# A change to a kernel

A Trainium2 kernel in raw Bass. Each change is traced through the code before it is run; then its result is given, and at the end why.

## The inputs

From the reference program:

~~~python
kernel_name = 'mk_adj_resnorm_d2_adj_r2_f76ee5'
~~~

The reference program's inputs, by name, type and shape:

~~~text
x: float32 [16, 512, 128]
adj: float32 [16, 512, 512]
nodemask: float32 [16, 512]
L0_gnn_weight: float32 [5, 128, 128]
L0_gnn_w_ih: float32 [384, 128]
L0_gnn_w_hh: float32 [384, 128]
L0_gnn_b_ih: float32 [384]
L0_gnn_b_hh: float32 [384]
L1_gnn_W1: float32 [5, 128, 256]
L1_gnn_b1: float32 [5, 256]
L1_gnn_W2: float32 [5, 256, 128]
L1_gnn_b2: float32 [5, 128]
L1_gnn_fusion_w: float32 [5]
~~~

## The kernel

This version passes the check below. Parts that the changes do not touch are left out, as marked.

~~~python
from contextlib import ExitStack
from math import e as EULER
import concourse.bass as bass
from concourse import mybir
ALU = mybir.AluOpType
ACT = mybir.ActivationFunctionType
AX_X = mybir.AxisListType.X
F32 = mybir.dt.float32
F16 = mybir.dt.float16
F8 = mybir.dt.float8e4
U32 = mybir.dt.uint32
P = 128
B, N, D = 16, 512, 128
L = 5
NI = N // P
K = B * L
GROUPS = [list(range(25)), [0, 1, 2, 3, 4, 5, 6, 7, 8], [0, 9, 10, 11, 12, 13, 14],
          [6, 7, 8, 12, 13, 14], [3, 4, 5, 9, 10, 11]]
G = len(GROUPS)
HID = 256
NH = HID // P
Q = 4
S = P // Q
NC = B // Q
EPS = 1e-5
WARM_UP = 6
WSCALE = 1024.0
# ... lines 28 to 44 left out
LAYER = [GRAPH[:t].count(g) for t, g in enumerate(GRAPH)]
# ... lines 46 to 63 left out
TAIL = NC - 1
SLOT = [Q * sum(len(m) for m in GROUPS[1:g]) for g in range(1, G + 1)]
# ... lines 66 to 71 left out
BATCH_EA = {n: i + 1 for i, n in enumerate(("selt", "A01", "A2", "B0a", "B0b", "B1a", "B1b", "Sa", "Sb",
                                            "Ta", "Tb", "Db"))}
BATCH_GP = {n: i + 1 for i, n in enumerate(("zero", "sel", "ge", "le", "br", "bda", "row"))}
EARLY = K - 2
assert E0 == Q * TAIL
COLS_OF = [slice(S if t >= K - Q else 0, N) for t in range(K)]
# ... lines 78 to 83 stand in the diff
    for name, at in BATCH_AT.items():
        if at == (k, half):
            return name
# ... lines 87 to 95 left out
def graph_net_kernel(nc, x, adj, nodemask, weight, w_ih, w_hh, b_ih, b_hh, W1, b1, W2, b2, fusion_w, out):
    ctx = ExitStack()
    with ctx:
        def sb(name, shape, dt):
            return ctx.enter_context(nc.sbuf_tensor(name, shape, dt))
        def pb(name, shape):
            return ctx.enter_context(nc.psum_tensor(name, shape, F32))
        def sem(name):
            return ctx.enter_context(nc.semaphore(name))
# ... lines 105 to 111 left out
        AG = sb("AG", [P, 2, 2, N], F16)
        Y = sb("Y", [P, 4, NI, D], F32)
# ... lines 114 to 118 left out
        WC = sb("WC", [P, L, 2, 3, D], F16)
# ... lines 120 to 122 left out
        IDF = sb("IDF", [P, P], F32)
        I32 = sb("I32", [P, S], F32)
        rows_m, rows_i, rows_h, rows_1 = 0, B * NI, B * NI + 3, B * NI + 6
        ROWS = sb("ROWS", [rows_1 + G * NH, P], F32)
# ... lines 127 to 134 left out
        MV = sb("MV", [P, 4 + NC, NI, 2], F32)
        VE = sb("VE", [P, 4 + NC, NI + 1], F32)
        RS = sb("RS", [P, 4 + NC, NI + 1], F32)
# ... lines 138 to 143 stand in the diff
        CMT = sb("CMT", [P, G, S], F32)
        FW = sb("FW", [P, G], F32)
        FX = sb("FX", [P, G], F32)
        EC = sb("EC", [P, G], F32)
        FS = sb("FS", [P, 4], F32)
        MS = sb("MS", [P, G], F32)
        DEG = sb("DEG", [P, 3, G * NC], F32)
# ... lines 151 to 157 stand in the diff
        ZO = sb("ZO", [P, D], F32)
        scr = BD[:, :, :, :, :].rearrange("p g c q s -> p (g c q s)")
        WI = scr[:, 0:3 * D].rearrange("p (g e) -> p g e", g=3)
# ... lines 161 to 175 left out
        pZ = pb("pZ", [P, N])
# ... lines 177 to 189 left out
        AGE = as_flat[:, 7 * D:8 * D].bitcast(F16).rearrange("p (h q n) -> p h q n", h=2, q=Q)
# ... lines 191 to 203 left out
        GM = as_part(848, PACK)
        BR = as_part(976, PACK)
# ... lines 206 to 210 left out
        LAST_BANKS = [pA2[:, 1, :], pC, pA2[:, 0, :], pC, pA2[:, 1, :], pR, pZ]
        LAST_PARTS = [slice(0, 3), slice(3, G)]
# ... lines 213 to 225 left out
        ld_g = sem("ld_g")
        st_y = [sem(f"st_y{i}") for i in range(4)]
        st_z = sem("st_z")
# ... lines 229 to 249 left out
        b2_v = sem("b2_v")
        chain = sem("chain")
        deg_v = sem("deg_v")
        BD_STEPS = 4 + Q
        bd_p = sem("bd_p")
# ... lines 255 to 266 left out
        z_mm = sem("z_mm")
        in_mm = sem("in_mm")
        sig_r = sem("sig_r")
        sig_z = sem("sig_z")
# ... lines 271 to 281 left out
        f_ym = sem("f_ym")
        f_y = sem("f_y")
        f_st = sem("f_st")
# ... lines 285 to 290 stand in the diff
        f_on = sem("f_on")
        f_dn = sem("f_dn")
        f_dv = sem("f_dv")
        c_mm = sem("c_mm")
        c_ea = sem("c_ea")
# ... lines 296 to 303 left out
        z_v = sem("z_v")
        z_p = sem("z_p")
        z_o = sem("z_o")
# ... lines 307 to 325 left out
        def _(sp):
            def load_x(b):
                if b >= 3:
                    sp.wait_ge(nat_lo, b - 2)
                    sp.wait_ge(x_t, b - 2)
                sp.dma_start(XS[:, b % 3, :, :], x[b, :, :].rearrange("(i p) d -> p i d", p=P)).then_inc(ld_x[b % 3], 16)
            def load_a(b):
                sp.dma_start(AS[:, b % 3, :, :], adj[b, :, :].rearrange("(i p) n -> p i n", p=P)).then_inc(ld_a[b % 3], 16)
            def transpose(t):
                b = GRAPH[t]
                if LAYER[t] == 0:
                    sp.wait_ge(nat_lo, b + 1)
# ... lines 338 to 340 left out
                else:
                    sp.wait_ge(ag_mm, t - 1)
                    if LAYER[t - 2] == 0 and t >= 4:
                        sp.wait_ge(turn[t % 2], 16 * ((t - 2) // 2))
                    sp.wait_ge(h_lo, KEPT[PREV[t]])
# ... lines 346 to 348 left out
            def turn_back(b):
                sp.wait_ge(h_lo, KEPT[FINAL[b]])
                if b < 4:
                    sp.wait_ge(bd_p, BD_STEPS - 1)
                else:
                    sp.wait_ge(st_y[b % 4], 32 * (b // 4))
# ... lines 355 to 368 stand in the diff
            sp.dma_start(WHS, w_hh.rearrange("(g c) d -> c g d", c=P)).then_inc(ld_wh, 16)
            sp.dma_start(WI, w_ih.rearrange("(g c) d -> c g d", c=P)).then_inc(ld_wi, 16)
            sp.dma_start(WL[:, 0, :], weight[0, :, :]).then_inc(ld_wi, 16)
            for i in range(NI):
                sp.dma_start(AS[:, 0, i, :], adj[0, i * P:(i + 1) * P, :]).then_inc(ld_a0[i], 16)
            sp.wait_ge(ld_wi, 32)
# ... lines 375 to 379 left out
            sp.dma_start(WL[:, 1:L, :], weight[1:L, :, :].rearrange("l d e -> d l e")).then_inc(ld_wl, 16)
# ... lines 381 to 387 left out
                        store_y(b)
            for b in range(B - 4):
                if FINAL[b] + SCALED[b] + 5 >= K:
# ... lines 391 to 401 stand in the diff
            g_.memset(IDF[:, :], 0.0).then_inc(ident, 1)
            pool.wait_ge(ident, 1)
            g_.affine_select(out=IDF[:, :], in_=IDF[:, :], compare_op=ALU.not_equal, fill=1.0,
                             base=0, pattern=[[-1, P]], channel_multiplier=1).then_inc(ident, 1)
# ... lines 406 to 411 stand in the diff
                for run in runs_of(members):
                    last = g_.memset(CM[:, g, run[0]:run[-1] + 1], 1.0)
            last.then_inc(masks0, 1)
# ... lines 415 to 419 left out
            def first_state(t):
# ... lines 421 to 426 left out
                g_.tensor_tensor(H[:, b, :], HT[:, b, 0, :], HT[:, b, 1, :], ALU.add).then_inc(hm, 1)
            def kept_share(k):
# ... lines 429 to 433 left out
                pool.wait_ge(sig_z, k + 1)
                cs = COLS_OF[k]
                g_.tensor_tensor(ZH[:, cs], Z[:, cs], H[:, b, cs], ALU.mult).then_inc(zh_p, 1)
            def halves(b):
# ... lines 438 to 440 left out
                g_.tensor_tensor(YM[:, :, :], y_halves(b)[:, 0], y_halves(b)[:, 1], ALU.add).then_inc(f_sum, 1)
# ... lines 442 to 445 left out
            def residual(b):
                pool.wait_ge(f_ym, b + 1)
                if b >= 4:
                    pool.wait_ge(st_y[b % 4], 32 * (b // 4))
                pool.wait_ge(ld_xr[b % 3], 16 * (b // 3 + 1))
                g_.tensor_tensor(Y[:, b % 4, :, :], YM[:, :, :], XR[:, b % 3, :, :], ALU.add).then_inc(f_y, 1)
            def inverse_root(b):
                w = b % 4
                if b >= 4:
                    pool.wait_ge(f_on, b - 3)
                if b < E0:
                    pool.wait_ge(f_mv, b + 1)
                    g_.tensor_scalar(VE[:, w, 0:NI], MV[:, w, :, 1], 1.0 + EPS, EPS * EPS, ALU.mult, ALU.add)
                    g_.tensor_scalar(VE[:, w, NI:NI + 1], MV[:, w, 0:1, 1], EPS, None, ALU.add).then_inc(f_sc, 1)
                    pool.wait_ge(f_sc, 3 * b + 1)
                    g_.tensor_tensor(RS[:, w, :], VE[:, w, :], NHALF[:, 0:NI + 1], ALU.pow).then_inc(f_sc, 1)
                    pool.wait_ge(f_sc, 3 * b + 2)
                    g_.tensor_tensor(VE[:, w, 0:NI], MV[:, w, :, 0], RS[:, w, 0:NI], ALU.mult)
                    g_.tensor_tensor(VE[:, w, NI:NI + 1], MV[:, w, 0:1, 0], RS[:, w, NI:NI + 1], ALU.mult).then_inc(f_sc, 1)
                    pool.wait_ge(f_sc, 3 * b + 3)
                    g_.tensor_scalar(NB[:, w, :], VE[:, w, :], -1.0, None, ALU.mult).then_inc(f_nb, 1)
# ... lines 467 to 475 stand in the diff
            def prepare_batch(k):
                at = [sum(len(m) for m in GROUPS[1:g]) for g in range(1, G + 1)]
                if k == 55:
# ... lines 479 to 496 left out
                elif 59 <= k < 61:
# ... lines 498 to 503 left out
                    if g == G - 1:
                        last.then_inc(g_gp, 1)
                        pool.wait_ge(g_gp, BATCH_GP["bda"])
                        rows = BD[:, 0, 0:TAIL, :, 0:len(GROUPS[0])].rearrange("p c q n -> p (c q) n")
                        g_.tensor_scalar(rows, rows, IDF[:, BIAS_ROW:BIAS_ROW + 1], None, ALU.add).then_inc(g_gp, 1)
                elif k == 57:
                    for g in range(1, G):
                        part = GM[:, SLOT[g - 1]:SLOT[g]]
# ... lines 512 to 515 left out
                    for g in range(1, G):
                        part = GM[:, SLOT[g - 1]:SLOT[g]]
# ... lines 518 to 520 left out
                    for g in range(1, G):
                        part = BR[:, SLOT[g - 1]:SLOT[g]]
# ... lines 523 to 526 left out
            def early_messages(k):
# ... lines 528 to 531 left out
                g_.tensor_copy(AGE[:, :, GRAPH[k] - E0, :], AG[:, k % 2, :, 0:S]).then_inc(e_ag, 1)
            def early_share():
                pool.wait_ge(e_z, 1)
                g_.tensor_tensor(ZHE.rearrange("p (q n) -> p q n", q=Q), ZE.rearrange("p (q n) -> p q n", q=Q),
                                 HP, ALU.mult).then_inc(e_zh, 1)
            def early_root():
                pool.wait_ge(e_var, 3)
# ... lines 539 to 545 stand in the diff
                last.then_inc(f_dn, 1)
            links = [0]
            def link(ins):
                links[0] += 1
                ins.then_inc(bd_p, 1)
                pool.wait_ge(bd_p, links[0])
            def prepare(k):
                if k == 6:
                    pool.wait_ge(fw_x, 1)
                    g_.tensor_tensor(FW[:, :], EC[:, :], FX[:, :], ALU.pow).then_inc(fw_p, 1)
# ... lines 556 to 559 left out
                elif 8 <= k < 8 + G:
                    g = k - 8
                    if g == 0:
                        pool.wait_ge(ld_c, 16 * Q)
# ... lines 564 to 567 left out
                elif k == 13:
                    pool.wait_ge(cols_v, 2)
                    ins = g_.tensor_tensor(AMF, AMF, I32[:, None, :].to_broadcast([P, G * NC, S]), ALU.add)
# ... lines 571 to 584 left out
                elif 19 <= k < 19 + Q:
                    rows = slice(S * (k - 19), S * (k - 19) + S)
# ... lines 587 to 604 left out
            for k in range(2, K):
# ... lines 606 to 630 left out
                for b in range(B):
                    if k == FINAL[b] + TURNED[b] and b < B - 2:
                        residual(b)
                    if k == FINAL[b] + SCALED[b] - 1 and b < E0:
                        inverse_root(b)
                prepare(k)
# ... lines 637 to 647 stand in the diff
            tr = nc.tensor.transpose
            pe.wait_ge(ident, 2)
            for _ in range(WARM_UP):
                mm(pHN[:, 0:P], IDF[:, :], IDF[:, :], start=True, stop=True)
# ... lines 652 to 656 left out
            def merge(l, bank):
                mm(bank[:, 0:3 * D], WLT[:, l, :], WIT, start=True, stop=True).then_inc(wc_mm, 1)
            def aggregate(k):
# ... lines 660 to 666 left out
                for i in range(NI):
# ... lines 668 to 671 left out
                    for h in range(2):
                        last = mm(pA2[:, k % 2, :], NAT[:, k % 2, h, i, :], A8[:, b, i, :],
                                  start=(h == 0 and i == 0), stop=(h == 1 and i == NI - 1))
                last.then_inc(ag_mm, 1)
            def split_product(bank, w_hi, w_lo, v_hi, v_lo, start, stop):
# ... lines 677 to 683 stand in the diff
                if k < 2:
                    pe.wait_ge(x_hi, k + 1)
                    pe.wait_ge(x_lo, k + 1)
                elif LAYER[k] == 0:
                    pe.wait_ge(turn[k % 2], 16 * (k // 2))
# ... lines 689 to 698 stand in the diff
            def first_gates_of_state():
                hi, lo = HT[:, 0, 0, :], HT[:, 0, 1, :]
# ... lines 701 to 712 left out
                split_product(pZ[:, :], WH[:, 0, 1, :], WH[:, 1, 1, :], hi, lo, True, False)
            def gates_of_messages(k):
                l, cs = LAYER[k], COLS_OF[k]
                ag = [AG[:, k % 2, h, cs] for h in range(2)]
                wc = [[WC[:, l, h, g, :] for g in range(3)] for h in range(2)]
                if k == NEW_LAYER[l]:
# ... lines 719 to 731 stand in the diff
                for i in range(NI):
                    for h in range(2):
                        last = mm(AGC, NAT[:, (K - 1) % 2, h, i, :], A8[:, B - 1, i, 0:S],
                                  start=(h == 0 and i == 0), stop=(h == 1 and i == NI - 1))
                last.then_inc(e_ac, 1)
            def early_gates():
                ht = [HT[:, E0:E0 + Q, h, 0:S] for h in range(2)]
                ag = [AGE[:, h, :, :] for h in range(2)]
                wh = [[WH[:, h, g, :] for g in range(3)] for h in range(2)]
                wc = [[WC[:, L - 1, h, g, :] for g in range(3)] for h in range(2)]
# ... lines 742 to 746 left out
                pe.wait_ge(e_ag, Q - 1)
# ... lines 748 to 752 left out
                product(banks[2], wc, 1, ag, False, True).then_inc(e_mm, 1)
                product(banks[3], wc, 2, ag, True, True).then_inc(e_mm, 1)
            def early_back():
                pe.wait_ge(e_h, 2)
                tr(pA2[:, 0, 0:P], HE, IDF[:, :]).then_inc(e_tr, 1)
            def back(b):
                pe.wait_ge(h_v, FINAL[b] + 1)
                if b == BY_DMA:
                    pe.wait_ge(g_dv, 1)
                if b == E0:
                    pe.wait_ge(g_fu, 2)
                if b == B - 1:
                    pe.wait_ge(t_v, K)
                elif b > BY_DMA:
                    pe.wait_ge(f_ym, b)
                for i in range(NI):
                    last = tr(BACK_BANKS[b][:, i * P:(i + 1) * P], H[:, b, i * P:(i + 1) * P], IDF[:, :])
                last.then_inc(f_mm, 1)
            def conv_a(c, bank):
                pe.wait_ge(ag_lo, K)
                pe.wait_ge(e_x, 1)
# ... lines 774 to 808 stand in the diff
                if stage == "prep":
                    pe.wait_ge(g_gp, BATCH_GP["bda"])
                    pe.wait_ge(ld_g, 64)
                    tr(pC[:, 0:P], SEL, IDF[:, :])
                    tr(pC[:, P:P + G], ROWS[0:G, :], IDF[0:G, 0:G]).then_inc(g_mm, 1)
                    mm(short, SEL, BDA[:, :, P:WIDE], start=True, stop=True).then_inc(g_mm, 1)
                elif stage == "A01":
                    pe.wait_ge(f_x1, 2 * Q)
# ... lines 817 to 821 left out
                elif stage == "A2":
                    pe.wait_ge(f_x1, TAIL * Q)
                    pe.wait_ge(g_ea, BATCH_EA["A01"])
                    mm(pC[:, 0:WIDE], X1[:, 2, :], BDA[:, 2, :], start=True, stop=True).then_inc(g_mm, 1)
                elif stage in ("B0", "B1"):
                    h = int(stage[1])
                    pe.wait_ge(g_ea, BATCH_EA["B0a" if h else "A2"])
                    mm(wide[0], W1S[:, 0, h * P:(h + 1) * P], YTB[:, :, 0:P], start=True, stop=True).then_inc(g_mm, 1)
                    if h == 0:
                        pe.wait_ge(f_ym, E0)
# ... lines 832 to 869 left out
            def between(k):
                if k == 2:
                    pe.wait_ge(ld_wl, 16)
                    pe.wait_ge(cols_v, 1)
                    for l in range(1, L):
                        last = tr(pC[:, (l - 1) * D:l * D], WL[:, l, :], IDF[:, :])
                    last.then_inc(wl_t, 1)
                if 3 <= k < L + 2:
                    l = k - 2
                    if l == 1:
                        pe.wait_ge(wl_v, 1)
                    else:
                        pe.wait_ge(wc_lo, l - 1)
                    merge(l, pF if l % 2 else pC)
            def first_messages():
                pe.wait_ge(ld_r, 16 * 4)
                rows = ROWS.shape[0]
# ... lines 887 to 898 left out
            tr(pIN[:, 3 * D:4 * D], WL[:, 0, :], IDF[:, :]).then_inc(wi_t, 1)
# ... lines 900 to 903 left out
            for k in range(1, K):
# ... lines 905 to 916 left out
                between(k)
                if at := batch_stage(k, 1):
                    batch(at)
                if k == EARLY - 1:
                    early_aggregate()
                    back(E0)
# ... lines 923 to 952 stand in the diff
            conv_sum(range(3, G), FUT)
        @block.scalar
        def _(act):
            fn = nc.scalar.activation
# ... lines 957 to 961 left out
            def load_weights(k):
                if k == 3:
                    act.dma_start(FW[:, :], fusion_w.partition_broadcast(P)).then_inc(ld_f, 16)
                if 4 <= k < 4 + Q:
                    q = k - 4
# ... lines 967 to 973 stand in the diff
                    act.dma_start(W1S[:, :, :], W1.rearrange("g d e -> d g e")).then_inc(ld_g, 16)
                if k == 18:
                    act.dma_start(W2S[:, :, :, :], W2.rearrange("g (j h) e -> h g j e", j=NH)).then_inc(ld_g, 16)
                if k == EARLY - 12:
                    act.wait_ge(a_cast, 2 * (B - 1))
                    act.dma_start(XE, x[E0:E0 + Q, 0:S, :]).then_inc(ld_e, 16)
# ... lines 980 to 989 left out
            def natural_hi(t):
# ... lines 991 to 996 left out
                fn(NAT[:, t % 2, 0, :, :], XS[:, b % 3, :, :], ACT.Copy).then_inc(nat_hi, 1)
# ... lines 998 to 1000 left out
            def merged_hi(l, bank):
                act.wait_ge(wc_mm, l + 1)
                fn(WC[:, l, 0, :, :].rearrange("p g d -> p (g d)"), bank[:, 0:3 * D], ACT.Copy,
                   scale=WSCALE).then_inc(wc_hi, 1)
# ... lines 1005 to 1012 left out
            def reset_gate(k):
# ... lines 1014 to 1016 left out
                cs = COLS_OF[k]
                fn(R[:, cs], pR[:, cs], ACT.Sigmoid, bias=BRZ[:, 0:1], scale=UNSCALE).then_inc(sig_r, 1)
            def update_gate(k):
                act.wait_ge(z_mm, k + 1)
# ... lines 1021 to 1023 left out
                cs = COLS_OF[k]
                fn(Z[:, cs], pZ[:, cs], ACT.Sigmoid, bias=BRZ[:, 1:2], scale=UNSCALE).then_inc(sig_z, 1)
            def new_gate(k):
                act.wait_ge(u_v, k + 1)
                cs = COLS_OF[k]
                fn(pIN[:, cs], T[:, cs], ACT.Tanh, bias=BI[:, 2:3], scale=UNSCALE).then_inc(n_a, 1)
# ... lines 1030 to 1035 left out
            def early_hi():
                act.wait_ge(e_ac, 1)
                fn(AGE[:, 0, Q - 1, :], AGC, ACT.Copy).then_inc(e_hi, 1)
            def early_gate(out, bank, bias, done):
                act.wait_ge(e_mm, 1)
                fn(out, bank, ACT.Sigmoid, bias=bias, scale=UNSCALE).then_inc(done, 1)
            def early_new():
                act.wait_ge(e_t, 2)
# ... lines 1044 to 1050 stand in the diff
                       bias=NB[0:S, w, NI:NI + 1], scale=RS[0:S, w, NI:NI + 1]).then_inc(f_x1, 1)
                    blocks = list(blocks)[1:] + [0]
                for i in blocks:
                    if b < E0 and i == 0:
                        act.wait_ge(f_x1, b + 1)
                    last = fn(Y[:, w, i, :], Y[:, w, i, :], ACT.Identity,
                              bias=NB[:, w, i:i + 1], scale=RS[:, w, i:i + 1])
                last.then_inc(f_on, 1)
            def read_a(c, bank):
                act.wait_ge(c_mm, 1)
                fn(YT[:, :], bank[:, 0:COL[G]], ACT.Copy).then_inc(c_ea, 1)
            def read_b(part, bank):
                act.wait_ge(c_mm, 2 + part)
                act.wait_ge(zero_p, 1)
                groups = LAST_PARTS[part]
                n = COL[groups.stop] - COL[groups.start]
                for g in range(groups.start, groups.stop):
                    for h in range(NH):
                        at = h * n + COL[g] - COL[groups.start]
                        last = fn(H1[:, h, g, :].rearrange("p (q n) -> p q n", n=S)[:, :, 0:ROWS_OF[g]],
# ... lines 1071 to 1076 stand in the diff
                if stage == "prep":
                    act.wait_ge(g_mm, BATCH_MM["selt"])
                    fn(SELT, pC[:, 0:P], ACT.Copy).then_inc(g_ea, 1)
                elif stage == "A01":
                    act.wait_ge(g_mm, BATCH_MM["A01"])
                    fn(YTB[:, 0:2, :].rearrange("p c x -> p (c x)"), pC[:, 0:2 * WIDE], ACT.Copy).then_inc(g_ea, 1)
                elif stage == "A2":
                    act.wait_ge(g_mm, BATCH_MM["A2"])
                    fn(YTB[:, 2, :], pC[:, 0:WIDE], ACT.Copy).then_inc(g_ea, 1)
                elif stage in ("B0", "B1"):
# ... lines 1087 to 1089 left out
                    fn(H1B[:, h, :, 0:P], wide[0], ACT.Relu, bias=B1[:, 0, h:h + 1]).then_inc(g_ea, 1)
# ... lines 1091 to 1094 left out
                elif stage == "S":
# ... lines 1096 to 1098 left out
                    fn(STB[:, :, 0:P].rearrange("p c (q n) -> p c q n", q=Q)[:, :, :, 0:n],
                       wide[0].rearrange("p c (q n) -> p c q n", q=Q)[:, :, :, 0:n], ACT.Copy).then_inc(g_ea, 1)
# ... lines 1101 to 1120 left out
            fn(WH[:, 0, :, :].rearrange("p g d -> p (g d)"), pA2[:, 1, 0:3 * D], ACT.Copy,
               scale=WSCALE).then_inc(wh_hi, 1)
# ... lines 1123 to 1135 left out
            for k in range(1, K):
# ... lines 1137 to 1161 left out
                if k == EARLY + 1:
                    read_a(TAIL, LAST_BANKS[0])
                    read_b(0, LAST_BANKS[1])
                reset_gate(k)
                update_gate(k)
                if k == 1:
# ... lines 1168 to 1173 stand in the diff
                if k == EARLY - 1:
                    early_gate(RE, pRE, BRZ[:, 0:1], e_r)
# ... lines 1176 to 1197 stand in the diff
            links = [0]
            def link(ins):
                links[0] += 1
                ins.then_inc(chain, 1)
                dve.wait_ge(chain, links[0])
# ... lines 1203 to 1224 left out
            def candidate(k):
                cs = COLS_OF[k]
# ... lines 1227 to 1232 left out
            def new_state(k):
                cs = COLS_OF[k]
# ... lines 1235 to 1257 left out
            def early_stats():
# ... lines 1259 to 1267 left out
                v.tensor_scalar(VE[:, 4 + TAIL, 1:2], MV[:, 4 + TAIL, 1:2, 1], EPS, None, ALU.add).then_inc(e_var, 1)
            def early_x():
                dve.wait_ge(e_rs, 1)
                v.tensor_scalar(X1[:, TAIL, :], YE, MV[:, 4 + TAIL, 1, 0:1], RS[:, 4 + TAIL, 1:2],
                                ALU.subtract, ALU.mult).then_inc(e_x, 1)
            def masked(b):
# ... lines 1274 to 1280 left out
                v.tensor_tensor(YM[:, :, :], src, MASK[:, b, :].unsqueeze(2).to_broadcast([P, NI, D]), ALU.mult).then_inc(f_ym, 1)
            def stats_of_rows(b):
                dve.wait_ge(f_y, b + 1)
                for i in range(NI):
                    last = v.bn_stats(ST[:, i, :], Y[:, b % 4, i, :])
                last.then_inc(f_st, 1)
            def variances(b):
                w = b % 4
                dve.wait_ge(f_st, b + 1)
                if b >= 4:
                    dve.wait_ge(f_nb, b - 3)
# ... lines 1292 to 1301 stand in the diff
                stats_of_rows(b)
                variances(b)
            def scales(b):
                w = b % 4
# ... lines 1306 to 1313 stand in the diff
                last.then_inc(f_dv, 1)
            def masked_residual(b):
                dve.wait_ge(f_mm, b - BY_DMA + 1)
                dve.wait_ge(st_y[b % 4], 32 * (b // 4))
# ... lines 1318 to 1323 left out
            def softmax_shift():
                dve.wait_ge(ld_f, 16)
                link(v.tensor_reduce(FS[:, 1:2], FW[:, :], AX_X, ALU.max))
                v.tensor_scalar(FX[:, :], FW[:, :], FS[:, 1:2], None, ALU.subtract).then_inc(fw_x, 1)
# ... lines 1328 to 1332 left out
            def sum_degrees():
# ... lines 1334 to 1337 left out
                link(v.tensor_scalar(DG[1], DG[2], -1.0, 1.0, ALU.mult, ALU.add))
                link(v.transpose(CMT[:, :, :].bitcast(U32).rearrange("p g s -> p (g s)"),
                                 CM[:, :, :].bitcast(U32).rearrange("p g s -> p (g s)")))
                v.tensor_tensor(DG[2].rearrange("p (g c) -> p g c", g=G), DG[1].rearrange("p (g c) -> p g c", g=G),
                                CMT[:, :, 0:1].to_broadcast([P, G, NC]), ALU.mult).then_inc(deg_v, 1)
            def transpose_adjacency():
# ... lines 1344 to 1356 stand in the diff
                    v.tensor_copy(WLT[:, 1:L, :].rearrange("p l d -> p (l d)"), pC[:, :]).then_inc(wl_v, 1)
                if 3 <= k < L + 2:
                    merged_lo(k - 2, pF if (k - 2) % 2 else pC)
                if k == 3:
                    for q in range(Q):
                        v.tensor_copy(ONE[S * q:S * q + S, 1:2], MASK[0:S, E0 + q, 0:1])
# ... lines 1363 to 1367 left out
                elif k == 8:
                    softmax_scale()
                elif k == 14:
                    sum_degrees()
                elif k == 17:
# ... lines 1373 to 1378 stand in the diff
                dve.wait_ge(g_gp, BATCH_GP["br"])
                blocks = BDD[:, :, 0:PACK]
                v.tensor_tensor(blocks, pF[:, 0:TAIL * PACK].rearrange("p (c x) -> p c x", c=TAIL),
                                GM[:, None, :].to_broadcast([P, TAIL, PACK]), ALU.mult)
                v.tensor_scalar(STB[:, :, BIAS_ROW], pC[:, P:P + 1].to_broadcast([P, TAIL]), FW[:, 0:1], None, ALU.mult)
                link(v.tensor_tensor(STB[:, :, WIDE:WIDE + G - 1],
                                     pC[:, None, P + 1:P + G].to_broadcast([P, TAIL, G - 1]),
                                     FW[:, None, 1:G].to_broadcast([P, TAIL, G - 1]), ALU.mult))
                v.tensor_tensor(blocks, blocks, BR[:, None, :].to_broadcast([P, TAIL, PACK]), ALU.add).then_inc(g_dv, 1)
            def batch_first():
                dve.wait_ge(g_mm, BATCH_MM["Da"])
                v.scalar_tensor_tensor(out=FUB[:, :, :], in0=wide[0], scalar=0.0, in1=X1[:, 0:TAIL, :],
                                       op0=ALU.max, op1=ALU.add).then_inc(g_fu, 1)
            def batch_sum():
                dve.wait_ge(g_mm, BATCH_MM["sum"])
                dve.wait_ge(g_fu, 1)
                v.tensor_tensor(FUB[:, :, :], wide[1], FUB[:, :, :], ALU.add).then_inc(g_fu, 1)
# ... lines 1396 to 1404 left out
                v.tensor_scalar(VE[:, 4:4 + TAIL, 0], MV[:, 4:4 + TAIL, 0, 1], EPS, None, ALU.add).then_inc(g_z, 1)
            def batch_normalise():
                dve.wait_ge(g_rs, 1)
                for c in range(TAIL):
                    last = v.tensor_scalar(FUB[:, c, :], FUB[:, c, :], MV[:, 4 + c, 0, 0:1], RS[:, 4 + c, 0:1],
                                           ALU.subtract, ALU.mult)
                last.then_inc(g_zo, 1)
            def stats_z():
                dve.wait_ge(c_mm, 8)
# ... lines 1414 to 1423 stand in the diff
            dve.wait_ge(wh_hi, 1)
            split_lo(WH[:, 0, :, :], WH[:, 1, :, :], pA2[:, 1, :]).then_inc(wh_lo, 1)
# ... lines 1426 to 1433 left out
            v.tensor_scalar(BHN[:, :], BH[:, 2:3], WSCALE, None, ALU.mult).then_inc(cols_v, 1)
# ... lines 1435 to 1440 left out
            for k in range(1, K):
# ... lines 1442 to 1481 left out
                for b in range(B):
                    if k == FINAL[b] + TURNED[b] and b < E0:
                        masked(b)
                    if k == FINAL[b] + TURNED[b] + 1 and b < E0:
                        if b < BY_DMA:
                            stats_of_rows(b)
                        else:
                            stats(b)
                if k == EARLY - 1:
                    early_candidate()
                if k == EARLY:
# ... lines 1493 to 1508 stand in the diff
def kernel(**inputs):
    import numpy as _np
    import concourse.bacc as _bacc
# ... lines 1512 to 1522 left out
~~~

## The check

Each version is built for the chip and then run in the instruction-level simulator with its race detector on. The run must end, and the outputs must be finite and agree with the reference within bounds. A version can fail by a data race, a semaphore race, a deadlock, NaN or inf, wrong values, a read of memory that it has not written, or a refusal by the build. The simulator fills memory that was never written with NaN and refuses most reads of bytes that still belong to an earlier tile.

## Change 1, to the kernel above

~~~diff
--- before.py
+++ after.py
@@ -78,6 +78,7 @@
 ROWS_OF = [S if max(m) >= S // 2 else S // 2 for m in GROUPS]
 BIAS_ROW = len(GROUPS[0])
 assert BIAS_ROW < S
+LAST_BIAS_ROW = P - S + BIAS_ROW
 assert ROWS_OF == [S] + [S // 2] * (G - 1)
 COL = [sum(Q * r for r in ROWS_OF[:g]) for g in range(G + 1)]
 def batch_stage(k, half):
@@ -138,6 +139,8 @@
         NB = sb("NB", [P, 4, NI + 1], F32)
         NHALF = sb("NHALF", [P, G * NC], F32)
         ONE = sb("ONE", [P, 2], F32)
+        EPSC = sb("EPSC", [P, 2], F32)
+        SD = sb("SD", [P, 2, NI + 1], F32)
         BD = sb("BD", [P, G, NC, Q, S], F32)
         X1 = sb("X1", [P, NC, D], F32)
         CM = sb("CM", [P, G, S], F32)
@@ -151,7 +154,7 @@
         DG = [DEG[:, i, :] for i in range(3)]
         W1S = sb("W1S", [P, G, HID], F32)
         W2S = sb("W2S", [P, G, NH, D], F32)
-        B2S = sb("B2S", [P, G, D], F32)
+        BDT = sb("BDT", [P, G, Q, S], F32)
         YT = sb("YT", [P, COL[G]], F32)
         H1 = sb("H1", [P, NH, G, P], F32)
         S2 = sb("S2", [P, G, D], F32)
@@ -285,6 +288,7 @@
         f_mv = sem("f_mv")
         f_var = sem("f_var")
         f_rs = sem("f_rs")
+        f_sd = sem("f_sd")
         f_nb = sem("f_nb")
         f_sc = sem("f_sc")
         f_x1 = sem("f_x1")
@@ -355,14 +359,16 @@
                 sp.dma_start_transpose(y_halves(b).rearrange("p h i d -> p (h i) d"),
                                        HT[:, b, :, :].rearrange("p h n -> p (h n)")).then_inc(back_t[b % 2], 16)
             def store_y(b):
-                sp.wait_ge(f_on, b + 1)
-                if E0 <= b < B - 2:
+                if b < B - 2:
+                    sp.wait_ge(f_on, b + 1)
+                if E0 <= b < B - 1:
                     sp.wait_ge(f_dn, b - E0 + 1)
                 if b >= B - 2:
-                    sp.wait_ge(f_dv, b - B + 3)
+                    sp.wait_ge(f_dv, B - b)
                 sp.dma_start(out[b, S:P, :], Y[S:P, b % 4, 0, :]).then_inc(st_y[b % 4], 16)
-                sp.dma_start(out[b, P:N, :].rearrange("(i p) d -> p i d", p=P),
-                             Y[:, b % 4, 1:NI, :]).then_inc(st_y[b % 4], 16)
+                n = 2 if b == B - 1 else NI
+                sp.dma_start(out[b, P:n * P, :].rearrange("(i p) d -> p i d", p=P),
+                             Y[:, b % 4, 1:n, :]).then_inc(st_y[b % 4], 16)
             def store_z(c):
                 sp.wait_ge(g_zo, 1)
                 sp.dma_start(out[Q * c:Q * c + Q, 0:S, :], FUB[:, c, :]).then_inc(st_z, 16)
@@ -391,11 +397,13 @@
                     store_y(b)
             for c in range(TAIL):
                 store_z(c)
-            for b in range(B - 4, B):
+            for b in (B - 4, B - 3, B - 1, B - 2):
                 store_y(b)
+            sp.wait_ge(z_o, 1)
+            sp.dma_start(out[E0:B, 0:S, :], ZO[:, :]).then_inc(st_z, 16)
             for slot in range(4):
                 sp.wait_ge(st_y[slot], 32 * (B // 4))
-            sp.wait_ge(st_z, 16 * NC)
+            sp.wait_ge(st_z, 16 * (NC + 1))
         @block.gpsimd
         def _(pool):
             g_ = nc.gpsimd
@@ -406,6 +414,8 @@
             g_.memset(ONE[:, :], 1.0).then_inc(consts, 1)
             g_.memset(EC[:, :], EULER)
             g_.memset(NHALF[:, :], -0.5)
+            g_.memset(EPSC[:, 0:1], EPS * EPS)
+            g_.memset(EPSC[:, 1:2], EPS)
             g_.memset(CM[:, :, :], 0.0).then_inc(masks0, 1)
             pool.wait_ge(masks0, 1)
             for g, members in enumerate(GROUPS):
@@ -467,9 +477,6 @@
                     return
                 pool.wait_ge(f_var, b - E0 + 1)
                 g_.tensor_tensor(RS[:, w, 0:NI], VE[:, w, 0:NI], NHALF[:, 0:NI], ALU.pow).then_inc(f_rs, 1)
-            def inverse_root_z():
-                pool.wait_ge(z_v, 3)
-                g_.tensor_tensor(RS[:, 4 + TAIL, 0:1], VE[:, 4 + TAIL, 0:1], NHALF[:, 0:1], ALU.pow).then_inc(z_p, 1)
             def inverse_roots_batch():
                 pool.wait_ge(g_z, 3)
                 g_.tensor_tensor(RS[:, 4:4 + TAIL, 0], VE[:, 4:4 + TAIL, 0], NHALF[:, 0:TAIL], ALU.pow).then_inc(g_rs, 1)
@@ -539,7 +546,6 @@
                 g_.tensor_tensor(RS[:, 4 + TAIL, 1:2], VE[:, 4 + TAIL, 1:2], NHALF[:, 0:1], ALU.pow).then_inc(e_rs, 1)
             def normalise(b, blocks):
                 w = b % 4
-                pool.wait_ge(f_nb, b + 1)
                 for i in blocks:
                     last = g_.tensor_scalar(Y[:, w, i, :], Y[:, w, i, :], MV[:, w, i, 0:1], RS[:, w, i:i + 1],
                                             ALU.subtract, ALU.mult)
@@ -637,11 +643,11 @@
                 prepare_batch(k)
             assert links[0] == BD_STEPS - 1
             residual(B - 2)
+            pool.wait_ge(f_nb, E0 + 2)
             normalise(E0, range(2))
-            inverse_root(B - 2)
-            normalise(E0 + 1, range(2, NI))
-            inverse_root(B - 1)
-            inverse_root_z()
+            normalise(E0 + 1, range(2))
+            pool.wait_ge(f_rs, 3)
+            normalise(B - 2, range(2))
         @block.tensor
         def _(pe):
             mm = nc.tensor.matmul
@@ -677,7 +683,7 @@
                 mm(bank, w_hi, v_hi, start=start, stop=False)
                 mm(bank, w_hi, v_lo, start=False, stop=False)
                 return mm(bank, w_lo, v_hi, start=False, stop=stop)
-            def gates_of_state(k, between=lambda: None):
+            def gates_of_state(k):
                 b = GRAPH[k]
                 cs = COLS_OF[k]
                 ht = [HT[:, b, h, cs] for h in range(2)]
@@ -689,10 +695,11 @@
                 if k > 0:
                     pe.wait_ge(t_v, k)
                 split_product(pHN[:, cs], WH[:, 0, 2, :], WH[:, 1, 2, :], ht[0], ht[1], True, True)
+                if k == K - 1:
+                    conv_b(0, LAST_BANKS[1])
                 if k > 0:
                     pe.wait_ge(sig_r, k)
                 split_product(pR[:, cs], WH[:, 0, 0, :], WH[:, 1, 0, :], ht[0], ht[1], True, False)
-                between()
                 if k > 0:
                     pe.wait_ge(sig_z, k)
                 split_product(pZ[:, cs], WH[:, 0, 1, :], WH[:, 1, 1, :], ht[0], ht[1], True, False)
@@ -719,13 +726,10 @@
                     pe.wait_ge(wc_lo, l + 1)
                 pe.wait_ge(ag_lo, k + 1)
                 split_product(pR[:, cs], wc[0][0], wc[1][0], ag[0], ag[1], False, True).then_inc(r_mm, 1)
-                if k < K - 1:
-                    split_product(pZ[:, cs], wc[0][1], wc[1][1], ag[0], ag[1], False, True).then_inc(z_mm, 1)
+                split_product(pZ[:, cs], wc[0][1], wc[1][1], ag[0], ag[1], False, True).then_inc(z_mm, 1)
                 if k > 0:
                     pe.wait_ge(h_v, k)
                 split_product(pIN[:, cs], wc[0][2], wc[1][2], ag[0], ag[1], True, True).then_inc(in_mm, 1)
-                if k == K - 1:
-                    split_product(pZ[:, cs], wc[0][1], wc[1][1], ag[0], ag[1], False, True).then_inc(z_mm, 1)
             def early_aggregate():
                 pe.wait_ge(turn[(K - 1) % 2], 16 * ((K - 1) // 2))
                 pe.wait_ge(g_fu, 2)
@@ -774,35 +778,33 @@
                 mm(bank[:, 0:COL[1]], X1[:, c, :], BD[:, 0, c, :, :], start=True, stop=True)
                 mm(bank[:, COL[1]:COL[G]].rearrange("p (g q n) -> p g q n", g=G - 1, q=Q), X1[:, c, :],
                    BD[:, 1:G, c, :, 0:S // 2], start=True, stop=True).then_inc(c_mm, 1)
-            def conv_b(groups, bank):
+            def conv_b(part, bank):
+                groups = LAST_PARTS[part]
                 n = COL[groups.stop] - COL[groups.start]
+                if part == 0:
+                    pe.wait_ge(c_ea, 1)
                 for g in range(groups.start, groups.stop):
                     for h in range(NH):
                         at = h * n + COL[g] - COL[groups.start]
                         last = mm(bank[:, at:at + COL[g + 1] - COL[g]], W1S[:, g, h * P:(h + 1) * P],
                                   YT[:, COL[g]:COL[g + 1]], start=True, stop=True)
                 last.then_inc(c_mm, 1)
-            def conv_s(groups, bank, behind_first=lambda: None):
+            def conv_s(groups, bank):
                 for j, g in enumerate(groups):
                     for h in range(NH):
                         last = mm(bank[:, j * P:(j + 1) * P], H1[:, h, g, :], W2S[:, g, h, :],
                                   start=(h == 0), stop=(h == NH - 1))
-                    if j == 0:
-                        behind_first()
                 last.then_inc(c_mm, 1)
-            def conv_d(c, groups, bank, biased=False):
+            def conv_d(groups, bank):
                 for j, g in enumerate(groups):
-                    last = mm(bank[:, j * P:(j + 1) * P], BD[:, g, c, :, :].rearrange("p q n -> p (q n)"), S2[:, g, :],
-                              start=not biased, stop=not biased or j == len(groups) - 1)
+                    last = mm(bank[:, j * P:(j + 1) * P], BDT[:, g, :, :].rearrange("p q n -> p (q n)"), S2[:, g, :],
+                              start=True, stop=True)
                 last.then_inc(c_mm, 1)
             def conv_sum(groups, bank):
                 for g in groups:
                     last = mm(bank, IDF[:, :], H1[:, 0, g, :], start=False, stop=(g == G - 1))
                 if g == G - 1:
                     last.then_inc(c_mm, 1)
-            def biases(groups, bank):
-                pe.wait_ge(b2_v, 1)
-                mm(bank, IDF[:, :], B2S[:, groups, :].rearrange("p g e -> p (g e)"), start=True, stop=False)
             wide = [t[:, 0:TAIL * P].rearrange("p (c x) -> p c x", c=TAIL) for t in (pC, pF)]
             short = pF[:, 0:TAIL * PACK].rearrange("p (c x) -> p c x", c=TAIL)
             def batch(stage):
@@ -923,30 +925,25 @@
                 if k == EARLY:
                     early_back()
                     back(E0 + 1)
-                if k == EARLY + 1:
-                    pe.wait_ge(c_ea, 1)
-                    conv_b(LAST_PARTS[0], LAST_BANKS[1])
-                    gates_of_messages(k)
-                else:
-                    gates_of_messages(k)
+                gates_of_messages(k)
                 if k <= 2:
                     aggregate(k + 1)
-            back(E0 + 2)
-            conv_b(LAST_PARTS[1], LAST_BANKS[2])
-            pe.wait_ge(sig_r, K)
-            biases(LAST_PARTS[0], LAST_BANKS[5][:, 0:3 * D])
-            pe.wait_ge(sig_z, K)
-            biases(LAST_PARTS[1], LAST_BANKS[6][:, 0:2 * D])
+            back(B - 2)
+            conv_b(1, LAST_BANKS[2])
             pe.wait_ge(f_ym, B - 1)
             mm(FUT, IDF[:, :], X1[:, TAIL, :], start=True, stop=False)
             pe.wait_ge(c_ea, 2)
-            conv_s(range(0, 3), LAST_BANKS[3], lambda: back(B - 1))
+            conv_s(range(0, 3), LAST_BANKS[3])
+            back(B - 1)
             pe.wait_ge(c_ea, 3)
             conv_s(range(3, G), LAST_BANKS[4])
+            pe.wait_ge(b2_v, 2)
+            pe.wait_ge(sig_r, K)
             pe.wait_ge(c_ea, 4)
-            conv_d(TAIL, range(0, 3), LAST_BANKS[5], True)
+            conv_d(range(0, 3), LAST_BANKS[5])
+            pe.wait_ge(sig_z, K)
             pe.wait_ge(c_ea, 5)
-            conv_d(TAIL, range(3, G), LAST_BANKS[6], True)
+            conv_d(range(3, G), LAST_BANKS[6])
             pe.wait_ge(c_ea, 6)
             conv_sum(range(0, 3), FUT)
             pe.wait_ge(c_ea, 7)
@@ -967,7 +964,7 @@
                     act.dma_start(AB[S * q:S * q + S, :, :],
                                   adj.rearrange("(c q) n m -> q n c m", q=Q)[q, 0:S, :, 0:S]).then_inc(ld_c, 16)
                 if k == 13:
-                    act.dma_start(B2S[:, :, :], b2.partition_broadcast(P)).then_inc(ld_g, 16)
+                    act.dma_start(S2[P - S:P, :, :], b2.partition_broadcast(S)).then_inc(ld_g, 16)
                     act.wait_ge(cols_t, 1)
                     act.dma_start(ROWS[0:G, :], b2).then_inc(ld_g, 16)
                 if k == 14:
@@ -1044,7 +1041,7 @@
                 fn(pINE, TE, ACT.Tanh, bias=BI[:, 2:3], scale=UNSCALE).then_inc(e_n, 1)
             def normalise(b, blocks=range(NI)):
                 w = b % 4
-                act.wait_ge(f_nb, b + 1)
+                act.wait_ge(f_nb, b + 1 if b < B - 2 else b)
                 if b < E0:
                     n = b % Q
                     fn(X1[S * n:S * n + S, b // Q, :], Y[0:S, w, 0, :], ACT.Identity,
@@ -1071,6 +1068,12 @@
                                   bank[:, at:at + COL[g + 1] - COL[g]].rearrange("p (q n) -> p q n", q=Q), ACT.Relu,
                                   bias=B1[:, g, h:h + 1])
                 last.then_inc(c_ea, 1)
+            def deviation(b):
+                act.wait_ge(f_mv, b + 1)
+                fn(SD[:, b % 2, 0:NI], MV[:, b % 4, :, 1], ACT.Sqrt, bias=EPSC[:, 0:1], scale=1.0 + EPS).then_inc(f_sd, 1)
+            def deviation_z():
+                act.wait_ge(z_v, 2)
+                fn(SD[:, 0, NI:NI + 1], MV[:, 4 + TAIL, 0:1, 1], ACT.Sqrt, bias=EPSC[:, 1:2], scale=1.0).then_inc(z_p, 1)
             wide = [t[:, 0:TAIL * P].rearrange("p (c x) -> p c x", c=TAIL) for t in (pC, pF)]
             short = pF[:, 0:TAIL * PACK].rearrange("p (c x) -> p c x", c=TAIL)
             def batch(stage):
@@ -1168,6 +1171,8 @@
                     natural_hi(3)
                 if EARLY - 1 <= k <= EARLY:
                     masked(E0 + k - EARLY + 1)
+                if k == EARLY + 1:
+                    normalise(E0, range(2, NI))
                 new_gate(k)
                 if k <= 2:
                     aggregated_hi(k + 1)
@@ -1176,22 +1181,31 @@
                     early_gate(ZE, pZE, BRZ[:, 1:2], e_z)
                     early_new()
             read_b(1, LAST_BANKS[2])
-            normalise(E0, range(2, NI))
-            normalise(E0 + 1, range(2))
-            for part, groups in enumerate(LAST_PARTS):
+            fn(FS[:, 3:4], ONE[:, 0:1], ACT.Sqrt)
+            def read_s(part):
                 act.wait_ge(c_mm, 4 + part)
+                groups = LAST_PARTS[part]
                 n = (groups.stop - groups.start) * D
-                fn(S2[:, groups, :].rearrange("p g e -> p (g e)"), LAST_BANKS[3 + part][:, 0:n],
-                   ACT.Copy).then_inc(c_ea, 1)
-            for part, groups in enumerate(LAST_PARTS):
+                fn(S2[0:LAST_BIAS_ROW, groups, :].rearrange("p g e -> p (g e)"),
+                   LAST_BANKS[3 + part][0:LAST_BIAS_ROW, 0:n], ACT.Copy).then_inc(c_ea, 1)
+            def read_d(part):
                 act.wait_ge(c_mm, 6 + part)
+                groups = LAST_PARTS[part]
                 n = (groups.stop - groups.start) * D
                 fn(H1[:, 0, groups, :].rearrange("p g e -> p (g e)"), LAST_BANKS[5 + part][:, 0:n],
                    ACT.Relu).then_inc(c_ea, 1)
-            normalise(B - 2, range(2))
+            act.wait_ge(b2_v, 1)
+            read_s(0)
+            normalise(E0 + 1, range(2, NI))
+            deviation(B - 2)
+            read_s(1)
+            read_d(0)
+            read_d(1)
+            deviation(B - 1)
             normalise(B - 1, range(2, NI))
-            act.wait_ge(z_o, 1)
-            act.dma_start(out[E0:B, 0:S, :], ZO[:, :]).then_inc(st_z, 16)
+            act.dma_start(out[B - 1, 2 * P:N, :].rearrange("(i p) d -> p i d", p=P), Y[:, (B - 1) % 4, 2:NI, :])\
+                .then_inc(st_z, 16)
+            deviation_z()
         @block.vector
         def _(dve):
             v = nc.vector
@@ -1292,10 +1306,10 @@
                 for i in range(NI):
                     last = v.bn_aggr(MV[:, w, i, :], ST[:, i, :])
                 last.then_inc(f_mv, 1)
-                if b < E0:
-                    return
-                dve.wait_ge(f_mv, b + 1)
-                v.tensor_scalar(VE[:, w, 0:NI], MV[:, w, :, 1], 1.0 + EPS, EPS * EPS, ALU.mult, ALU.add).then_inc(f_var, 1)
+                if E0 <= b < B - 2:
+                    dve.wait_ge(f_mv, b + 1)
+                    v.tensor_scalar(VE[:, w, 0:NI], MV[:, w, :, 1], 1.0 + EPS, EPS * EPS, ALU.mult, ALU.add)\
+                        .then_inc(f_var, 1)
             def stats(b):
                 if b > 0:
                     dve.wait_ge(f_mv, b)
@@ -1306,8 +1320,13 @@
                 dve.wait_ge(f_rs, b - E0 + 1)
                 v.scalar_tensor_tensor(out=NB[:, w, 0:NI], in0=MV[:, w, :, 0], scalar=-1.0, in1=RS[:, w, 0:NI],
                                        op0=ALU.mult, op1=ALU.mult).then_inc(f_nb, 1)
+            def inverse(b):
+                dve.wait_ge(f_sd, b - B + 3)
+                dve.wait_ge(f_on, b - 3)
+                v.reciprocal(RS[:, b % 4, 0:NI], SD[:, b % 2, 0:NI]).then_inc(f_rs, 1)
             def normalise(b, blocks):
                 w = b % 4
+                dve.wait_ge(f_rs, b - E0 + 1)
                 for i in blocks:
                     last = v.tensor_scalar(Y[:, w, i, :], Y[:, w, i, :], MV[:, w, i, 0:1], RS[:, w, i:i + 1],
                                            ALU.subtract, ALU.mult)
@@ -1344,13 +1363,21 @@
                 dve.wait_ge(am_p, 2)
                 v.transpose(AT.rearrange("p g c m -> p (g c m)").bitcast(U32),
                             AM.rearrange("p g c m -> p (g c m)").bitcast(U32)).then_inc(deg_v, 1)
-                link(v.tensor_tensor(MS[:, :], FW[:, :], CMT[:, :, 0], ALU.mult))
+                link(v.tensor_scalar(MS[:, :], FW[:, :], IDF[:, LAST_BIAS_ROW:LAST_BIAS_ROW + 1], None, ALU.mult))
             def scale_biases():
                 dve.wait_ge(ld_g, 64)
                 for g in range(G):
-                    last = v.tensor_scalar(B2S[:, g, :], B2S[:, g, :], MS[:, g:g + 1], None, ALU.mult)
+                    rows = S2[P - S:P, g, :]
+                    last = v.tensor_scalar(rows, rows, MS[P - S:P, g:g + 1], None, ALU.mult)
                 last.then_inc(b2_v, 1)
                 dve.wait_ge(b2_v, 1)
+            def last_matrices():
+                dve.wait_ge(bd_p, BD_STEPS - 1)
+                for g in range(G):
+                    last = v.scalar_tensor_tensor(out=BDT[:, g, :, :], in0=CM[:, g:g + 1, :].to_broadcast([P, Q, S]),
+                                                  scalar=IDF[:, LAST_BIAS_ROW:LAST_BIAS_ROW + 1],
+                                                  in1=BD[:, g, TAIL, :, :], op0=ALU.mult, op1=ALU.add)
+                last.then_inc(b2_v, 1)
             def prepare(k):
                 if k == 2:
                     dve.wait_ge(wl_t, 1)
@@ -1373,6 +1400,8 @@
                     transpose_adjacency()
                 elif k == 18:
                     scale_biases()
+                elif k == 40:
+                    last_matrices()
             wide = [t[:, 0:TAIL * P].rearrange("p (c x) -> p c x", c=TAIL) for t in (pC, pF)]
             def batch_matrices():
                 dve.wait_ge(g_mm, BATCH_MM["bdd"])
@@ -1414,10 +1443,10 @@
                 v.bn_stats(ZST[:, :], FUT).then_inc(z_v, 1)
                 dve.wait_ge(z_v, 1)
                 v.bn_aggr(MV[:, 4 + TAIL, 0, :], ZST[:, :]).then_inc(z_v, 1)
-                dve.wait_ge(z_v, 2)
-                v.tensor_scalar(VE[:, 4 + TAIL, 0:1], MV[:, 4 + TAIL, 0:1, 1], EPS, None, ALU.add).then_inc(z_v, 1)
             def normalise_z():
                 dve.wait_ge(z_p, 1)
+                v.reciprocal(RS[:, 4 + TAIL, 0:1], SD[:, 0, NI:NI + 1]).then_inc(z_v, 1)
+                dve.wait_ge(z_v, 3)
                 v.tensor_scalar(ZO[:, :], FUT, MV[:, 4 + TAIL, 0, 0:1], RS[:, 4 + TAIL, 0:1],
                                 ALU.subtract, ALU.mult).then_inc(z_o, 1)
             transposed_lo(0, pF)
@@ -1493,16 +1522,19 @@
                     variances(E0)
                 prepare(k)
             masked(B - 2)
-            scales(B - 3)
+            scales(E0 + 1)
             new_state(K - 1)
             stats(B - 2)
             masked_residual(B - 1)
-            stats(B - 1)
-            scales(B - 2)
-            normalise(B - 2, range(2, NI))
-            stats_z()
+            dve.wait_ge(f_mv, B - 1)
+            stats_of_rows(B - 1)
+            inverse(B - 2)
+            variances(B - 1)
+            inverse(B - 1)
             scales(B - 1)
             normalise(B - 1, range(2))
+            stats_z()
+            normalise(B - 2, range(2, NI))
             normalise_z()
 _INS = ['x', 'adj', 'nodemask', 'L0_gnn_weight', 'L0_gnn_w_ih', 'L0_gnn_w_hh', 'L0_gnn_b_ih', 'L0_gnn_b_hh',
         'L1_gnn_W1', 'L1_gnn_b1', 'L1_gnn_W2', 'L1_gnn_b2', 'L1_gnn_fusion_w']
~~~

### Trace

1. The hunks, in the diff's order.
- `LAST_BIAS_ROW` = 128-32+25 = 121. New SBUF: `EPSC` [P,2], `SD` [P,2,5], `BDT` [P,5,4,32]. `B2S` goes. New semaphore `f_sd`.
- SP: `store_y` waits change. B-1 stores only block 0 (rows S:P) and block 1. The order becomes 12, 13, 15, 14. SP now stores `ZO`, and the final `st_z` target is 16*5.
- Pool: `EPSC` memsets; `inverse_root_z` and the last two `inverse_root` calls go; the `f_nb` wait moves out of `normalise`; the tail is reordered.
- PE: `between` goes; `conv_b(0)` moves into `gates_of_state(K-1)`; the `pZ` order changes; `biases` goes; `conv_d` uses `BDT`; the tail is reordered.
- ACT: b2 is loaded into `S2[96:128]`; `deviation`, `deviation_z`, `read_s`, `read_d` are new; the tail is reordered; ACT issues its own DMA of Y blocks 2..3 of B-1.
- DVE: `inverse` by reciprocal, `last_matrices` at k=40, a new `MS`, and a reordered tail.

2. Bias fold. `MS = FW * IDF[:,121]`, so only partition 121 is nonzero. `scale_biases` multiplies `S2[96:128]` by `MS[96:128]`, leaving FW*b2 in row 121 and zero in the other rows. `BDT = CM*IDF[:,121] + BD[:,g,TAIL]` adds the group mask to row 121. `read_s` writes partitions 0..120, so row 121 survives. `read_s(0)` follows `act.wait_ge(b2_v, 1)`, which orders it after DVE's scaling. Rows 122..127 are zero and therefore finite. Does `BD` carry an entry in row 121, node 25 of q=3? The lines that mask `BD` are left out; the node belongs to no group, and the earlier bias was masked in the same way.

3. `last_matrices` reads `BD` after `bd_p` >= 7, where BD_STEPS-1 = 7. Pool asserts that it makes 7 links, and the late `bda` addition touches only chunks 0..TAIL-1, so chunk TAIL is stable. PE waits `b2_v` >= 2 before `conv_d`, and DVE gives exactly two increments. This closes.

4. `c_mm` count: conv_a 1, b0 2, b1 3, s0 4, s1 5, d0 6, d1 7, sum 8. The readers wait 1; 2 and 3; 4 and 5; 6 and 7; `stats_z` 8. `c_ea` count: read_a 1, b0 2, b1 3, s0 4, s1 5, d0 6, d1 7. PE waits 1, 2, 3, 4, 5, 6, 7 in that order. Does moving `conv_b(0)` earlier form a cycle? It needs `read_a`, which ACT runs before `reset_gate(K-1)` and which needs `conv_a`. The call of `conv_a` is in left-out lines, so no cycle can be shown. The `sig_r` >= K-1 that PE awaits next comes from the earlier iteration. `conv_d` writes `pR` after `sig_r` >= K and `pZ` after `sig_z` >= K, so the gates have been read by then.

5. Root chain. `f_var` is raised for blocks 12 and 13 only, and Pool gives `f_rs` 1 and 2 for them. `inverse(14)` waits `f_sd` >= 1 and `f_on` >= 11, then gives `f_rs` 3. `inverse(15)` waits `f_sd` >= 2 and `f_on` >= 12, then gives 4. `scales(15)` waits `f_rs` >= 4. `f_nb`: twelve from Pool, two for 12 and 13, and one for 15, total 15. ACT's `normalise(15)` waits b = 15, which matches. `SD` uses row 0 for b=14 and row 1 for b=15; `deviation_z` writes row 0, column 4, apart from both. `EPSC` columns hold EPS² and EPS, written by Pool at the start, far ahead of ACT's tail on a dependence path through Pool's later increments.

6. Is there a cycle in the tails? DVE `inverse(14)` needs ACT `deviation(14)`, behind `read_s(0)` and `normalise(13)`. `read_s(0)` needs `conv_s(0..2)`, which needs `f_ym` >= 15, from DVE `masked(14)`, already issued. `normalise(13)` needs `f_nb` >= 14 from `scales(13)`, before `new_state(K-1)`. `deviation(15)` needs `f_mv` 16 from `variances(15)`, which follows only `inverse(14)`. No cycle appears in the printed tails.

7. Stores by SP. `f_on`: twelve for b<12, then 12, 13, 15, total 15. `f_dn`: Pool gives 12, 13, 14, and the waits are 1, 2, 3. `f_dv`: DVE normalises 15 first, then 14; SP waits `B - b`, which is 1 for 15 and 2 for 14. Blocks 0..1 of slot 2 come from Pool and 2..3 from DVE; both are awaited. `st_z`: three `store_z`, `ZO` and ACT's store make 5, matching the target of 80.

8. The store on ACT. The lines are `normalise(B - 1, range(2, NI))`, whose activations write `Y[:, 3, 2..3, :]` and end with `last.then_inc(f_on, 1)`, then at once `act.dma_start(out[B - 1, 2 * P:N, :]..., Y[:, (B - 1) % 4, 2:NI, :])`. Who orders the DMA read after the writes? No `act.wait_ge(f_on, B - 1)` stands between them. The last wait on this queue is `f_nb` >= 15, before the activations. The increment that would serve takes `f_on` to 15, and nothing awaits that value: SP's `store_y` skips `f_on` for b >= 14.

9. Does the shared queue order them? The Trainium skill's PSUM page says that the sequencer waits for earlier engine instructions to be dispatched, not completed. The DMA page says that the DMA engines do not wait on semaphores; any wait must be made by the issuing sequencer before dispatch. The DMA reads through its own path, so it may take bytes of Y before ACT's last one or two activations land. The kernel itself waits within one engine: Pool waits `ident` between memset and `affine_select`, and ACT waits `f_x1` before overwriting Y. The removed code waited `z_o` before its ACT store. The two accesses, ACT write and DMA read of slot 3, blocks 2 and 3, stay unordered.

10. Remaining places. `deviation_z` waits `z_v` >= 2; `normalise_z` waits `z_p` and then `z_v` >= 3. SP's `ZO` store waits `z_o`. `FS[:, 3:4]` takes a table-warming `Sqrt` of `ONE`, which Pool fills. These close.

11. Weighing. Counts and tails agree in the printed lines, and the bias fold is consistent. One fault stands: ACT's DMA reads Y right behind the writing activations with no wait, on every schedule. Unordered access is what the race detector reports, ahead of any value check. The forecast is a data race on Y slot 3; the remaining doubt is whether the detector takes ACT's program order as sufficient for a DMA issued there.

Verdict before the run: it fails with a data race (chance of passing: 17 in 100).

### Result

The version failed with a data race.

~~~text
RaceCondition: Single-core race (core 0)
READ(Y) without proper synchronization with prior op WRITE(Y) which is Activation instruction #591, but this READ is only synchronized with Activation instructions through #590. The current op is SDMA packets on HWDGE queue of Activation (qActDynamicHW) engines 0,1,2,3,4,5,6,7,8,9,10,11,12,13,14,15 (#56 on engine 0).
Prior Instruction I-5579 : ACT Activation wait:S[f_nb]>=15 out=[dt.float32@Y_set+1792:[[2048, 128], [1, 128]]] in=[dt.float32@Y_set+1792:[[2048, 128], [1, 128]], dt.float32@NB_set+17:[[20, 128], [1, 1]], dt.float32@RS_set+17:[[40, 128], [1, 1]], 0] func=ActivationFunctionType.Identity 
Current Instruction I-5581 : ACT DMACopy out=[dt.float32@out_dram_set+1015808:[[128, 128], [16384, 2], [1, 128]]] in=[dt.float32@Y_set+1792:[[2048, 128], [128, 2], [1, 128]]] queue=qActDynamicHW mode=Copy oob_is_err=True cce_op=AluOpType.bypass single_packet=False ant_dge_precooked=True  update:S[st_z]+=16
~~~

## Trying a fix

Steps 8 and 9 found this fault. I-5579, Activation #591, writes `Y_set+1792` = 3*512 + 2*128, slot 3, block 2; I-5581 reads from that offset, synchronized only through #590. A repair can make ACT await `normalise(B - 1, ...)`'s closing `f_on` increment, its 15th, before issuing.

~~~diff
--- before.py
+++ after.py
@@ -1204,4 +1204,5 @@
             deviation(B - 1)
             normalise(B - 1, range(2, NI))
+            act.wait_ge(f_on, B - 1)
             act.dma_start(out[B - 1, 2 * P:N, :].rearrange("(i p) d -> p i d", p=P), Y[:, (B - 1) % 4, 2:NI, :])\
                 .then_inc(st_z, 16)
~~~

The wait is met only by the completion of the last activation, and ACT finishes in order, so both block writes precede the DMA. `f_on` reaches 12 + 2 + 1 = 15 in the printed lines, so the count is exact and all of it is already issued on ACT: no cycle. The new risk is small. What may still show is a fault in the later `deviation_z`, `normalise_z` and store tail or in the values, which the race hid. Chance of passing: 86 in 100.

The patched version passed the check.

The run confirms that the wait closes the race and that none it hid now shows; the patched version was not run on a chip. It cures the fault. "12 + 2 + 1 = 15 in the printed lines" is not true of the 12: those calls stand in left-out lines, so that part is likely. No other printed place needs it.

## Why change 1 failed

The Trainium skill's PSUM page decides the case: updates attached to an engine instruction fire on its completion, while the sequencer goes on once earlier instructions are dispatched. Before the change SP stored these rows behind `sp.wait_ge(f_on, b + 1)`, which for b = 15 awaited the last activation of `normalise(B - 1, range(2, NI))`. By that rule a chip could store stale rows too.

The trace in hindsight. The forecast was right. Steps 8 and 9 decided it, and the run settles the doubt in step 11: the detector does not take ACT's program order as sufficient for a DMA issued there.

Step 6 is false in "which follows only `inverse(14)`": `variances(15)` also waits `f_st` >= 16 and `f_nb` >= 12. Its conclusion of no cycle in the tails is unharmed, since the patched version ran to its end.

Step 2's `BD` row 121 and step 4's `conv_a` call rested on left-out lines, and step 5's ordering of `EPSC` before its reads was assumed. The passing run of the patched version showed no fault in any of them.

To carry over, when a store is moved onto the queue of the engine that computes its data, check that the issuing queue waits for the completion of every instruction that writes it, through the last one's semaphore, through one raised only after it, or through an explicit drain of that engine; queue position does not give that order.
